# A change to a kernel

A Trainium2 kernel in raw Bass. Each change is traced through the code before it is run; then its result is given, and at the end why.

## The inputs

From the reference program:

~~~python
kernel_name = 'mk_xattn_ffn_d2_seqx_r8_1077e9'
~~~

The reference program's inputs, by name, type and shape:

~~~text
x: float32 [4, 256, 256]
ctx_2048: float32 [4, 1601, 256]
pos_BxS2: int32 [4, 1601]
itok_BxS_4096_4607: int32 [4, 256]
itok_BxS_0_1023: int32 [4, 256]
L0_xattn_Wq: float32 [2048, 256]
L0_xattn_Wk: float32 [512, 256]
L0_xattn_Wv: float32 [512, 256]
L0_xattn_Wo: float32 [256, 2048]
L0_xattn_q_norm_w: float32 [128]
L0_xattn_k_norm_w: float32 [128]
L0_ffn_gate_w: float32 [256, 32]
L0_ffn_w_gate: float32 [32, 256, 176]
L0_ffn_w_up: float32 [32, 256, 176]
L0_ffn_w_down: float32 [32, 176, 256]
L0_ffn_sw_gate: float32 [256, 352]
L0_ffn_sw_up: float32 [256, 352]
L0_ffn_sw_down: float32 [352, 256]
L1_xattn_W_kvc: float32 [256, 64]
L1_xattn_W_dq: float32 [256, 96]
L1_xattn_W_uq: float32 [96, 2048]
L1_xattn_W_qr: float32 [96, 1024]
L1_xattn_W_uk: float32 [64, 2048]
L1_xattn_W_kr: float32 [64, 64]
L1_xattn_W_uv: float32 [64, 2048]
L1_xattn_W_o: float32 [2048, 256]
L1_ffn_gate_w: float32 [256, 768]
L1_ffn_up_w: float32 [256, 768]
L1_ffn_down_w: float32 [768, 256]
L1_ffn_gate_scale: float32 [768]
L1_ffn_up_scale: float32 [768]
L1_ffn_down_scale: float32 [256]
~~~

## The kernel

This version passes the check below. Parts that the changes do not touch are left out, as marked.

~~~python
import concourse.bass as bass
from concourse import mybir
from contextlib import ExitStack
import numpy as np
F32 = mybir.dt.float32
BF16 = mybir.dt.bfloat16
I32 = mybir.dt.int32
U32 = mybir.dt.uint32
F16 = mybir.dt.float16
ALU = mybir.AluOpType
ACT = mybir.ActivationFunctionType
AX = mybir.AxisListType
P = 128
B, S, D = 4, 256, 256
# ... lines 15 to 17 left out
DC = D // P
KVH, REP, HD = 4, 4, 128
NK = S + CTX
KT = -(-NK // P)
KP = KT * P
BANKS = [(k, min(512, NK - k)) for k in range(0, NK, 512)]
NB = len(BANKS)
PAIRS = (KT + 1) // 2
HALF = HD // 2
ROUND = 1.5 * 2 ** 23
TURN = (6.28125, 0.0019340515136718750, 2 * np.pi - 6.28125 - 0.0019340515136718750)
PI_DOWN = float(np.nextafter(np.float32(np.pi), np.float32(0)))
LN_EPS = 1e-5
RMS_EPS = 1e-6
TILES = 2 * REP
# ... lines 33 to 44 left out
SCALE1 = 1.0 / float(np.sqrt(np.float32(HD1 + R1)))
RH = R1 // 2
NSTEP = BLOCKS // STEP_BLOCKS
FI = 768
# ... lines 49 to 72 left out
CHUNKS = [(4 * q, min(4, CT - 4 * q)) for q in range(-(-CT // 4))]
NCH = len(CHUNKS)
SLOTS = [
    ([], [("KV", 0)], [("KV", 1)]),
    ([("AT-", 1)], [("KV", 2)], [("WO-", 1)]),
    ([], [("Q", 0)], [("KV", 3)]),
    ([], [("Q", 1)], [("KV", 4)]),
    ([("KT", 0)], [("KV", 5)], [("KV", 6)]),
    ([("AT", 0)], [("KV", 7)], [("QT", 0)]),
# ... lines 82 to 90 stand in the diff
PER_GROUP = {"KV": PAIRS, "Q": 2, "KT": NB, "QT": 2, "AT": 2, "WO": 2}
ROPE_STEPS = 8
ROPE_STEPS_FIRST = 6
START_JOBS = [("wkv", 0)] + [("ctx", 0, q) for q in range(NCH)] + [("wq", 0), ("wkv", 1), ("wq", 1)]
START_ON_POOL = START_JOBS[1 + NCH:]
JOBS_AT = [((0, 0), ("wo", 0)), ((0, 2), ("wkv", 2)), ((0, 6), ("wq", 2)), ((0, 7), ("wo", 1)),
           ((1, 0), ("ctx", 1, 0)), ((1, 2), ("wkv", 3)), ((1, 6), ("wq", 3)), ((1, 7), ("wo", 2)),
           ((2, 0), ("ctx", 1, 1)), ((2, 2), ("ctx", 1, 2)), ((2, 3), ("ctx", 1, 3)), ((2, 6), ("wo", 3))]
for _b in range(2, B):
# ... lines 100 to 107 left out
def tasks_of(place, prep, first, last):
    found = []
    for kind, n in place:
# ... lines 111 to 113 left out
        elif kind in ("AT", "WO"):
            if not last:
                found.append((kind, n, 0))
        elif prep:
            found.append((kind, n, 1))
    return found
def projected(i, prep):
    return [x for place in SLOTS[i - 1] for x in place if x[0] in ("KV", "Q")] if i and prep else []
def attend(nc, t, x, groups=GROUPS):
    with Scope(nc, "att") as sc:
        kvT = sc.sb("kvT", [P, 2, 2, DC, KP], BF16)
        tab = sc.sb("tab", [P, 2, 2, KT, HALF])
        wkv = sc.sb("wkv", [P, 2, 2, DC, 2 * HD], BF16)
        wq = sc.sb("wq", [P, 2, 2, DC, REP * HD], BF16)
        wo = sc.sb("wo", [P, 2, 2, REP, D], BF16)
        kw, qw, ident = sc.sb("kw", [P, HD]), sc.sb("qw", [P, HD]), sc.sb("ident", [P, P])
        nhalf = sc.sb("nhalf", [P, REP])
        eps = sc.sb("eps", [P, 2, REP])
        kvraw = sc.sb("kvraw", [P, 4, 2, 2 * HD])
        qraw = sc.sb("qraw", [P, 2, REP, HD])
        kss, qss = sc.sb("kss", [P, 4, 2]), sc.sb("qss", [P, 2, REP])
        scaled, cosd, sind = (sc.sb(n, [P, REP, HD]) for n in ("scaled", "cosd", "sind"))
        rs = sc.sb("rs", [P, REP])
        rs_first = sc.sb("rs_first", [P, len(FIRST_ROWS), REP])
        kp = sc.sb("kp", [P, 2 * PAIRS, HD])
        qp = sc.sb("qp", [P, 2, REP, HD])
        K = sc.sb("K", [P, 2, 2, KP], BF16)
        V = sc.sb("V", [P, 2, KT, 2, HD], BF16)
        Q = sc.sb("Q", [P, 2, 2, TILES, P], BF16)
        mx = sc.sb("mx", [P, 2, NB])
        negmax = sc.sb("negmax", [P, 4])
        es = sc.sb("es", [P, 4, NB])
        rsum, rinv = sc.sb("rsum", [P, 4]), sc.sb("rinv", [P, 4])
        prob = sc.sb("prob", [P, 2, KP])
        pT = sc.sb("pT", [P, 2, 2, KT, P], BF16)
        attn = sc.sb("attn", [P, TILES, HD])
        aT = sc.sb("aT", [P, 2, 2, REP, P], BF16)
# ... lines 151 to 156 left out
        pos_i, pos = sc.sb("pos_i", [P, B * KT], I32), sc.sb("pos", [P, B * KT])
# ... lines 158 to 161 left out
        scores = sc.ps("scores", [P, NB * 512])
        pT_ps = [sc.ps(f"pT{i}", [P, 4, P]) for i in range(2)]
        out_ps = sc.ps("out", [P, 2, HD])
        aux = sc.ps("aux", [P, 512])
        flat = windows[:, :, :]
        spare = prob[:, :, :]
        start_from = {("wkv", 0): attn[:, 0:4, :].rearrange("p m d -> p (m d)"), ("wkv", 1): attn[:, 4:8, :].rearrange("p m d -> p (m d)"),
                      ("wq", 0): flat[:, 0, 0:1024], ("wq", 1): flat[:, 1, 0:1024],
# ... lines 170 to 172 left out
        names = ["const", "ident_in", "pad", "kv_done", "kvraw_ready", "vhi_ready", "k_ss", "v_lo", "q_done", "qraw_ready", "q_ss",
# ... lines 174 to 186 left out
        DONE = {"KV": "kv_done", "Q": "q_done", "KT": "kt_done", "QT": "qt_done", "AT": "at_done", "WO": "wo_done"}
        FREE = {"KV": "kvraw_ready", "Q": "qraw_ready", "KT": "kt_lo", "QT": "qt_lo", "AT": "at_lo", "WO": "x_added"}
        def nth(kind, n, g):
            if g == 0 and kind in ("KV", "Q"):
                return [m for k, m in FIRST_GROUP if k == kind].index(n) + 1
            return PER_GROUP[kind] * g + n + 1
        def key_rows(eng, n, g):
            if g > 0:
                eng.wait_ge(s["kp_done"], PAIRS * (g - 1) + n + 1)
            elif g == 0:
                for on, ready in ((FIRST_ON_VECTOR, "kp_vector"), (FIRST_ON_POOL, "kp_pool")):
# ... lines 198 to 203 stand in the diff
                return pT_ps[n][:, :, :].rearrange("p m k -> p (m k)")
            return aux[:, :]
        def pair(j):
            return min(2, KT - 2 * j)
        def quad(i):
            return min(4, KT - 4 * i)
        def each_group(eng, group, tail):
            for g in range(groups):
                group(g, g % 2, g == 0, g + 1 < groups)
            tail(groups)
        def split_from(job):
            kind = job[0]
            return {"wkv": lambda h: t["wkv_l"][:, 512 * h:512 * h + 512], "wq": lambda h: t["wq_l"][:, 1024 * h:1024 * h + 1024],
# ... lines 217 to 223 left out
        def split_to(job, a):
            if job[0] == "ctx":
                k0, m = CHUNKS[job[2]]
                return kvT[:, job[1] % 2, a, :, S + k0 * P:S + (k0 + m) * P]
            par = job[1] % 2
            return {"wkv": wkv[:, par, a, :, :].rearrange("p c n -> p (c n)"), "wq": wq[:, par, a, :, :].rearrange("p c n -> p (c n)"),
                    "wo": wo[:, par, a, :, :].rearrange("p h n -> p (h n)")}[job[0]]
        def store_of(job):
            par = job[1] % 2
            return {"wkv": (t["wkv_s"], wkv[:, par, :, :, :].rearrange("p a c n -> p (a c n)")), "wq": (t["wq_s"], wq[:, par, :, :, :].rearrange("p a c n -> p (a c n)")),
                    "wo": (t["wo_s"], wo[:, par, :, :, :].rearrange("p a h n -> p (a h n)"))}[job[0]]
        def split(job):
            return SPLITS.index(job) + 1
        def tokens(b):
            home = cosd[:, :, :] if b == 0 else flat[:, 1, 0:2 * D].rearrange("p (m d) -> p m d", d=HD)
            return home
        def angles(b):
            home = qp[:, :, :, :].rearrange("p n h d -> p (n h d)")[:, 0:KT * HALF] if b == 0 else flat[:, 0, 0:KT * HALF]
            return home
        with nc.Block() as block:
            @block.sync
            def _(sp):
# ... lines 246 to 303 left out
                for g in range(groups):
                    par, late = g % 2, g + 2
                    if g >= 3 and late < groups:
                        sp.wait_ge(s["kv_done"], nth("KV", PAIRS - 1, g))
                        sp.wait_ge(s["q_done"], nth("Q", 1, g))
                        sp.dma_start(wkv[:, par, :, :, :].rearrange("p a c n -> p (a c n)"), t["wkv_s"][late % KVH]).then_inc(load[par], 16)
                        sp.dma_start(wq[:, par, :, :, :].rearrange("p a c n -> p (a c n)"), t["wq_s"][late % KVH]).then_inc(wq_load[par], 16)
                    if g >= 3 and g + 1 < groups:
                        sp.wait_ge(s["wo_done"], nth("WO", 1, g - 1))
# ... lines 313 to 321 left out
                    if g == 2:
# ... lines 323 to 327 left out
                        sp.dma_start(wq[:, par, :, :, :].rearrange("p a c n -> p (a c n)"), t["wq_s"][late % KVH]).then_inc(wq_load[par], 16)
# ... lines 329 to 333 left out
            def _(pe):
# ... lines 335 to 340 left out
                def context_ready(gt, n):
# ... lines 342 to 347 left out
                    elif n == 0:
                        if gt % KVH == 0:
                            pe.wait_ge(s["xt_lo"], gt // KVH + 1)
                            pe.wait_ge(s["split_lo"], split(("ctx", gt // KVH, NCH - 1)))
                        if gt == 1:
                            pe.wait_ge(s["start_pool"], 2)
                        elif gt < KVH:
                            pe.wait_ge(s["split_lo"], split(("wkv", gt)))
                        else:
                            pe.wait_ge(load[gt % 2], 16 * (gt // 2 - 1))
                def task(kind, n, ahead, g, u):
# ... lines 359 to 370 stand in the diff
                                    last = nc.tensor.matmul(o, kvT[:, bp, a, c, k0:k0 + P], wkv[:, par, w, c, :],
                                                            start=(c, a, w) == (0, 0, 0), stop=(c, a) == (DC - 1, 1))
                    elif kind == "Q":
                        if n == 0:
                            if gt < 2:
                                pe.wait_ge(s["start_pool"], 1 + 2 * gt)
                            elif gt < KVH:
                                pe.wait_ge(s["split_lo"], split(("wq", gt)))
                            else:
# ... lines 380 to 386 stand in the diff
                        for m in range(quad(n)):
                            last = nc.tensor.transpose(bank[:, m * P:(m + 1) * P], kp[:, 4 * n + m, :], ident[:, :])
                    elif kind == "QT":
                        pe.wait_ge(s["qp_done"], nth("Q", n, gt))
                        for m in range(REP):
                            last = nc.tensor.transpose(bank[:, m * P:(m + 1) * P], qp[:, n, m, :], ident[:, :])
                    elif kind == "AT":
                        pe.wait_ge(s["o_done"], TILES * gt + 4 * n + 4)
                        for m in range(REP):
                            last = nc.tensor.transpose(aux[:, m * P:(m + 1) * P], attn[:, 4 * n + m, :], ident[:, :])
                    else:
# ... lines 398 to 402 left out
                        pe.wait_ge(s["at_lo"], nth("AT", n, gt))
                        for m in range(REP):
                            for a, w in ((0, 0), (0, 1), (1, 0)):
                                last = nc.tensor.matmul(aux[:, 0:D], aT[:, n, a, m, :], wo[:, par, w, m, :],
                                                        start=(m, a, w) == (0, 0, 0), stop=(m, a) == (REP - 1, 1))
                    last.then_inc(s[DONE[kind]], 1)
                def turn_tokens(b):
                    aux_free(s["xt_lo"], b + 1)
                    pe.wait_ge(s["xh_ready"], 2 * b + 2)
                    for n in range(2):
                        for c in range(DC):
                            last = nc.tensor.transpose(aux[:, c * S + n * P:c * S + (n + 1) * P], tokens(b)[:, DC * n + c, :], ident[:, :])
                    last.then_inc(s["xt_done"], 1)
                def near_keys(g):
# ... lines 417 to 420 left out
                    for m in range(tiles):
                        at = S + (k0 + m) * P
                        for c in range(DC):
                            for a, w in ((0, 0), (0, 1), (1, 0)):
                                last = nc.tensor.matmul(aux[:, m * ROW:(m + 1) * ROW], kvT[:, b % 2, a, c, at:at + P], wcat[:, w, c, :],
                                                        start=(c, a, w) == (0, 0, 0), stop=(c, a) == (DC - 1, 1))
                    last.then_inc(s["nk_done"], 1)
                def mean_row(b):
                    aux_free(s["mean_ready"], b + 1)
                    pe.wait_ge(s["sums_ready"], b + 1)
                    for c in range(DC):
                        last = nc.tensor.matmul(aux[0:1, 0:KVC], msum[:, c:c + 1], wk32[:, c, :], start=c == 0, stop=c == DC - 1)
                    last.then_inc(s["mean_done"], 1)
                def form_scores(g, u, i):
                    tile = TILES * g + i
                    if i == 0:
                        pe.wait_ge(s["qt_lo"], nth("QT", 1, g))
                    for k, (lo, n) in enumerate(BANKS):
                        if i == 0:
                            pe.wait_ge(s["kt_lo"], nth("KT", k, g))
                        wait(pe, s["exp_done"], NB * (tile - 1) + k + 1)
                        for a, w in ((0, 0), (0, 1), (1, 0)):
                            last = nc.tensor.matmul(scores[:, lo:lo + n], Q[:, u, a, i, :], K[:, u, w, lo:lo + n],
                                                    start=(a, w) == (0, 0), stop=a == 1)
                        last.then_inc(s["qk_done"], 1)
                def turn_probs(tile, i, j):
                    wait(pe, s["exp_done"], NB * tile + j + 1)
                    wait(pe, s["pt_lo"], NB * tile + j - 1)
# ... lines 449 to 452 left out
                def apply_values(tile, i, j, g, par):
                    if i == 0 and j == 0:
                        pe.wait_ge(s["v_lo"], PAIRS * (g + 1))
# ... lines 456 to 459 left out
                    pe.wait_ge(s["pt_lo"], NB * tile + j + 1)
                    for m in range(quad(j)):
                        k = 4 * j + m
                        for a, w in ((0, 0), (0, 1), (1, 0)):
                            last = nc.tensor.matmul(out_ps[:, i % 2, :], pT[:, i % 2, a, k, :], V[:, par, k, w, :],
                                                    start=(k, a, w) == (0, 0, 0), stop=(k, a) == (KT - 1, 1))
                    if j == NB - 1:
                        last.then_inc(s["pv_done"], 1)
                def slot(i, g, u, first, prep, last):
# ... lines 469 to 484 left out
                    for x_ in ahead:
                        task(*x_, g, u)
# ... lines 487 to 491 left out
                    for x_ in amid:
                        task(*x_, g, u)
# ... lines 494 to 496 left out
                    for x_ in behind:
                        task(*x_, g, u)
# ... lines 499 to 503 left out
                for kind, n in FIRST_GROUP:
                    if kind == "XT":
                        turn_tokens(0)
                    else:
                        task(kind, n, 0, 0, 0)
                each_group(pe, lambda g, u, first, prep: [slot(i, g, u, first, prep, False) for i in range(TILES)],
                           lambda g: [slot(i, g, 0, False, False, True) for i in range(3)])
            def halves(kind, n, gt, par):
                if kind == "KT":
                    return [K[:, par, a, 512 * n:512 * n + P * quad(n)] for a in range(2)]
                if kind == "QT":
                    return [Q[:, par, a, REP * n:REP * n + REP, :].rearrange("p h q -> p (h q)") for a in range(2)]
                return [aT[:, n, a, :, :].rearrange("p h q -> p (h q)") for a in range(2)]
            def rope(eng, order, kind, n, g, par, first=False):
                linked = s["rope_first" if first else "rope"]
                bp = g // KVH % 2
                if first:
                    base = ROPE_STEPS_FIRST * order
                elif g == 0:
                    base = ROPE_STEPS * FIRST_ON_POOL.index((kind, n))
                else:
                    base = ROPE_STEPS * (len(FIRST_ON_POOL) + len(POOL_ORDER) * (g - 1) + order)
                def step(k):
                    eng.wait_ge(linked, base + k)
                if kind == "KV":
                    m, raw_, weight, ss, out = pair(n), kvraw[:, n % 4, :, 0:HD], kw, kss[:, n % 4, :], kp[:, 2 * n:2 * n + pair(n), :]
                    cos, sin = (tab[:, bp, a, 2 * n:2 * n + m, :] for a in range(2))
                    shape = [P, m, HALF]
                    eng.wait_ge(s["kvraw_ready"], nth("KV", n, g))
                else:
                    m, raw_, weight, ss, out = REP, qraw[:, n, :, :], qw, qss[:, n, :], qp[:, n, :, :]
                    shape = [P, m, HALF]
                    cos, sin = (tab[:, bp, a, n:n + 1, :].to_broadcast(shape) for a in range(2))
                    eng.wait_ge(s["qraw_ready"], nth("Q", n, g))
                if first:
                    a, b, c = (prob[:, 0, k * REP * HD:k * REP * HD + m * HD].rearrange("p (m d) -> p m d", d=HD) for k in range(3))
                else:
                    a, b, c = scaled[:, 0:m, :], cosd[:, 0:m, :], sind[:, 0:m, :]
                eng.tensor_tensor(a, raw_[:, 0:m, :], weight[:, :].unsqueeze(1).to_broadcast([P, m, HD]), ALU.mult).then_inc(linked, 1)
# ... lines 543 to 545 left out
                eng.tensor_tensor(c[:, :, 0:HALF], a[:, :, HALF:HD], sin, ALU.mult).then_inc(linked, 1)
                eng.tensor_tensor(c[:, :, HALF:HD], a[:, :, 0:HALF], sin, ALU.mult).then_inc(linked, 1)
                scale = rs_first[:, FIRST_ON_VECTOR.index((kind, n)), 0:m] if first else rs[:, 0:m]
                if not first:
                    eng.wait_ge(s["k_ss" if kind == "KV" else "q_ss"], nth(kind, n, g))
                    eng.tensor_tensor(scale, ss[:, 0:m], eps[:, 0 if kind == "KV" else 1, 0:m], ALU.add).then_inc(linked, 1)
                step(3)
                eng.tensor_tensor(b[:, :, 0:HALF], b[:, :, 0:HALF], c[:, :, 0:HALF], ALU.subtract).then_inc(linked, 1)
                if not first:
                    step(5)
                    eng.tensor_tensor(scale, scale, nhalf[:, 0:m], ALU.pow).then_inc(linked, 1)
                else:
                    step(4)
                    eng.wait_ge(s["norm_first"], 2 * FIRST_ON_VECTOR.index((kind, n)) + 2)
                eng.tensor_tensor(b[:, :, HALF:HD], b[:, :, HALF:HD], c[:, :, HALF:HD], ALU.add).then_inc(linked, 1)
                step(ROPE_STEPS_FIRST if first else ROPE_STEPS)
                if kind == "KV":
                    wait(eng, s["kt_done"], nth("KT", n // 2, g - 1))
                else:
                    wait(eng, s["qt_done"], nth("QT", n, g - 1))
                eng.tensor_tensor(out, b, scale.unsqueeze(2).to_broadcast([P, m, HD]), ALU.mult)\
                    .then_inc(s["qp_done" if kind == "Q" else "kp_done" if g else "kp_vector" if first else "kp_pool"], 1)
            @block.scalar
            def _(act):
                def task(kind, n, ahead, g, u):
                    gt = g + ahead
                    par = (u + ahead) % 2
                    if kind == "WO":
                        return
# ... lines 575 to 581 stand in the diff
                        elif gt:
                            key_rows(act, n + 4, gt - 1)
                            wait(act, s["v_lo"], nth("KV", n + 4, gt - 1))
# ... lines 585 to 594 stand in the diff
                        if n == 0:
                            wait(act, s["pv_done"], TILES * (gt - 1))
                        act.wait_ge(s["kvraw_ready"], nth("KV", n, gt))
                        nc.scalar.activation(V[:, par, 2 * n:2 * n + m, 0, :], kvraw[:, n % 4, 0:m, HD:2 * HD], ACT.Copy).then_inc(s["vhi_ready"], 1)
                def probs_high(tile, i, j):
                    act.wait_ge(s["pt_done"], NB * tile + j + 1)
                    m = quad(j)
                    nc.scalar.activation(pT[:, i % 2, 0, 4 * j:4 * j + m, :], pT_ps[j % 2][:, 0:m, :], ACT.Copy).then_inc(s["pt_hi"], 1)
                def exponent(tile, i, k):
# ... lines 604 to 606 left out
                    nc.scalar.activation(prob[:, i % 2, lo:lo + n], scores[:, lo:lo + n], ACT.Exp, bias=negmax[:, i % 4:i % 4 + 1],
                                         scale=1.0, accum_out=es[:, i % 4, k:k + 1]).then_inc(s["exp_done"], 1)
                def output(tile, i):
                    act.wait_ge(s["pv_done"], tile + 1)
                    act.wait_ge(s["rinv_ready"], tile + 1)
                    nc.scalar.activation(attn[:, i, :], out_ps[:, i % 2, :], ACT.Copy, scale=rinv[:, i % 4:i % 4 + 1]).then_inc(s["o_done"], 1)
                def high(job, home, done):
                    src, dst = staged(job, home), split_to(job, 0)
                    if job[0] != "ctx":
                        nc.scalar.activation(dst, src, ACT.Copy).then_inc(done, 1)
                        return
                    for c in range(DC):
                        last = nc.scalar.activation(dst[:, c, :], src[:, c, :], ACT.Copy, accum_out=csum[:, job[1] % 2, c, job[2]:job[2] + 1])
                    last.then_inc(done, 1)
                def start_high(j):
                    act.wait_ge(start_in[j], 16)
                    high(START_JOBS[j], start_from[START_JOBS[j]], s["start_hi"])
                def split_high(j):
# ... lines 625 to 628 left out
                    elif job[0] == "wo":
                        if job[1] >= 2:
                            act.wait_ge(s["wo_done"], nth("WO", 1, job[1] - 2))
# ... lines 632 to 635 left out
                def tokens_high(b):
                    act.wait_ge(s["xt_done"], b + 1)
                    wait(act, s["nk_done"], NCH * (b - 1))
                    nc.scalar.activation(kvT[:, b % 2, 0, :, 0:S], aux[:, :].rearrange("p (c k) -> p c k", c=DC), ACT.Copy).then_inc(s["xt_hi"], 1)
# ... lines 640 to 643 left out
                def sines(b):
# ... lines 645 to 647 left out
                    nc.scalar.activation(cosines, cosines, ACT.Sin, bias=halfpi[:, 0:1], scale=-1.0).then_inc(s["trig_ready"], 1)
                def near_raw(g):
# ... lines 650 to 652 left out
                    nc.scalar.activation(raw[:, 0:m, :], aux[:, 0:m * ROW].rearrange("p (m n) -> p m n", n=ROW), ACT.Copy).then_inc(s["nk_raw"], 1)
                def mean_row(b):
                    act.wait_ge(s["mean_done"], b + 1)
                    wait(act, s["mean_out"], 16 * b)
                    nc.scalar.activation(mean[:, 0:KVC], aux[0:1, 0:KVC], ACT.Copy, scale=1.0 / CTX).then_inc(s["mean_ready"], 1)
                def slot(i, g, u, first, prep, last):
# ... lines 659 to 666 left out
                    for kind, n in projected(i, prep):
                        values_high(kind, n, g + 1, 1 - u)
                    if not last:
# ... lines 670 to 676 left out
                        if at == TURN_AT and b + 1 < B:
                            tokens_high(b + 1)
# ... lines 679 to 682 left out
                    for x_ in ahead:
                        task(*x_, g, u)
# ... lines 685 to 691 left out
                        exponent(tile, i, 1)
                    for x_ in amid:
                        task(*x_, g, u)
                    if not last:
                        exponent(tile, i, 2)
                        exponent(tile, i, 3)
                    for x_ in behind:
                        task(*x_, g, u)
                for j in (1, 0, 2, 5):
# ... lines 701 to 722 stand in the diff
                each_group(act, lambda g, u, first, prep: [slot(i, g, u, first, prep, False) for i in range(TILES)],
                           lambda g: [slot(i, g, 0, False, False, True) for i in range(3)])
            @block.vector
            def _(dve):
                def task(kind, n, ahead, g, u):
                    gt = g + ahead
                    par = (u + ahead) % 2
                    if kind in ("KV", "Q"):
                        return
                    if kind == "WO":
                        dve.wait_ge(s["wo_done"], nth("WO", n, gt))
                        tile = 2 * (gt // KVH) + n
                        nc.vector.tensor_tensor(x[:, tile, :], aux[:, 0:D], x[:, tile, :], ALU.add).then_inc(s["x_added"], 1)
                    else:
                        hi, lo = halves(kind, n, gt, par)
                        dve.wait_ge(s[kind.lower() + "_hi"], nth(kind, n, gt))
                        nc.vector.tensor_tensor(lo, bank_of(kind, n, gt)[:, 0:hi.shape[-1]], hi, ALU.subtract).then_inc(s[kind.lower() + "_lo"], 1)
                def raw_rows(kind, n, gt, par):
# ... lines 741 to 755 stand in the diff
                                                                  ALU.mult, ALU.mult, accum_out=qss[:, n, q:q + 1])
                        last.then_inc(s["q_ss"], 1)
                def row_max(tile, i):
                    for k, (lo, n) in enumerate(BANKS):
                        dve.wait_ge(s["qk_done"], NB * tile + k + 1)
                        nc.vector.reduce_max(mx[:, i % 2, k:k + 1], scores[:, lo:lo + n], AX.X).then_inc(s["bank_max"], 1)
                    dve.wait_ge(s["bank_max"], NB * tile + NB)
                    nc.vector.tensor_reduce(negmax[:, i % 4:i % 4 + 1], mx[:, i % 2, :], AX.X, ALU.max, negate=True).then_inc(s["negmax_ready"], 1)
                def row_sum(tile, i):
                    dve.wait_ge(s["exp_done"], NB * tile + NB)
# ... lines 766 to 768 left out
                def probs_low(tile, i, j):
                    dve.wait_ge(s["pt_hi"], NB * tile + j + 1)
# ... lines 771 to 777 left out
                def start_low(j):
                    job = START_JOBS[j]
                    dve.wait_ge(s["start_hi"], j + 1)
                    hi, lo, src = split_to(job, 0), split_to(job, 1), staged(job, start_from[job])
                    nc.vector.tensor_tensor(lo, src, hi, ALU.subtract).then_inc(s["start_vector"], 1)
                def tokens_low(b):
                    dve.wait_ge(s["xt_hi"], b + 1)
                    nc.vector.tensor_tensor(kvT[:, b % 2, 1, :, 0:S], aux[:, :].rearrange("p (c k) -> p c k", c=DC), kvT[:, b % 2, 0, :, 0:S],
                                            ALU.subtract).then_inc(s["xt_lo"], 1)
# ... lines 787 to 800 left out
                def trig_step(b, k):
# ... lines 802 to 805 left out
                    if k == 0:
                        if b >= 2:
                            key_rows(dve, PAIRS - 1, KVH * (b - 1) - 1)
                            dve.wait_ge(s["qp_done"], nth("Q", 1, KVH * (b - 1) - 1))
                        ins = V_.tensor_tensor(angle.rearrange("p (k f) -> p k f", f=HALF), pos[:, b * KT:(b + 1) * KT].unsqueeze(2).to_broadcast([P, KT, HALF]),
                                               invf[:, :].unsqueeze(1).to_broadcast([P, KT, HALF]), ALU.mult)
                    elif k == 1:
                        ins = V_.tensor_scalar(turns, angle, 1 / (2 * np.pi), None, ALU.mult)
                    elif k == 2:
                        ins = V_.tensor_scalar(turns, turns, ROUND, -ROUND, ALU.add, ALU.add)
                    elif k < 6:
# ... lines 817 to 820 left out
                def first_rows():
# ... lines 822 to 824 left out
                    nc.vector.tensor_scalar(segt[:, :], segt[:, :], 0.0, float(CTX - 1 + LOOKBACK), ALU.max, ALU.min).then_inc(s["row_ready"], 1)
                    dve.wait_ge(s["row_ready"], 2)
                    for b in range(B):
                        tiles = slice(b * TT // B, (b + 1) * TT // B)
                        nc.vector.tensor_scalar(first_row[:, tiles], segt[:, tiles], float(b * TAB_ROWS), None, ALU.add).then_inc(s["row_ready"], 1)
                def slot(i, g, u, first, prep, last):
# ... lines 831 to 838 left out
                    for x_ in ahead:
                        task(*x_, g, u)
# ... lines 841 to 846 left out
                    for x_ in amid + behind:
                        task(*x_, g, u)
# ... lines 849 to 851 left out
                    if b + 1 < B:
# ... lines 853 to 856 left out
                        if at == TURN_AT:
                            tokens_low(b + 1)
                        for k in TRIG_AT.get(at, ()):
# ... lines 860 to 864 left out
                    if (g, i) == (3, 3):
                        first_rows()
                dve.wait_ge(s["pad"], 7)
                token_stats(0)
                dve.wait_ge(s["small_in"], 32)
                nc.vector.tensor_copy(pos[:, :], pos_i[:, :]).then_inc(s["pos_ready"], 1)
                dve.wait_ge(s["pos_ready"], 1)
                for k in range(3):
                    trig_step(0, k)
# ... lines 874 to 891 stand in the diff
                dve.wait_ge(s["wcat_hi"], 2)
                nc.vector.tensor_tensor(wcat[:, 1, :, 0:KVC], wk32[:, :, :], wcat[:, 0, :, 0:KVC], ALU.subtract).then_inc(s["wcat_lo"], 1)
                nc.vector.tensor_tensor(wcat[:, 1, :, KVC:ROW], out_ps[:, :, 0:R1], wcat[:, 0, :, KVC:ROW], ALU.subtract).then_inc(s["wcat_lo"], 1)
                each_group(dve, lambda g, u, first, prep: [slot(i, g, u, first, prep, False) for i in range(TILES)],
                           lambda g: [slot(i, g, 0, False, False, True) for i in range(3)])
            @block.gpsimd
            def _(pool):
                def prep(g, par):
                    pool.wait_ge(s["trig_ready"], 2 * (g // KVH + 1))
                    for order, (kind, n) in enumerate(POOL_ORDER):
                        rope(pool, order, kind, n, g, par)
# ... lines 903 to 905 left out
                def start_low(j):
                    job = START_JOBS[j]
                    pool.wait_ge(s["start_hi"], j + 1)
                    hi, lo, src = split_to(job, 0), split_to(job, 1), staged(job, start_from[job])
                    nc.gpsimd.tensor_tensor(lo, src, hi, ALU.subtract).then_inc(s["start_pool"], 1)
# ... lines 911 to 925 left out
                nc.gpsimd.memset(eps[:, 1, :], RMS_EPS * HD).then_inc(s["pad"], 1)
# ... lines 927 to 934 left out
                for kind, n in FIRST_ROWS:
                    if (kind, n) in FIRST_ON_POOL:
                        rope(pool, 0, kind, n, 0, 0)
                        continue
                    order = FIRST_ON_VECTOR.index((kind, n))
                    ss, m = (kss[:, n % 4, :], pair(n)) if kind == "KV" else (qss[:, n, :], REP)
                    scale = rs_first[:, order, 0:m]
                    pool.wait_ge(s["k_ss" if kind == "KV" else "q_ss"], nth(kind, n, 0))
                    nc.gpsimd.tensor_tensor(scale, ss[:, 0:m], eps[:, 0 if kind == "KV" else 1, 0:m], ALU.add).then_inc(s["norm_first"], 1)
                    pool.wait_ge(s["norm_first"], 2 * order + 1)
                    nc.gpsimd.tensor_tensor(scale, scale, nhalf[:, 0:m], ALU.pow).then_inc(s["norm_first"], 1)
# ... lines 946 to 996 left out
def normalize(nc, t, name, x, hhl, h32=None, loads=(), rows=None, kept=None, rows_out=None):
    with Scope(nc, name) as sc:
# ... lines 999 to 1003 left out
        with nc.Block() as block:
# ... lines 1005 to 1028 left out
            def _(act):
                for n in range(TT):
                    act.wait_ge(s["t_done"], n + 1)
                    if h32 is not None:
                        nc.scalar.activation(h32[:, :, n * P:(n + 1) * P], ps[n % 4][:, :, :], ACT.Copy).then_inc(s["t_lo"], 1)
                        continue
                    nc.scalar.activation(hhl[:, 0, :, n * P:(n + 1) * P], ps[n % 4][:, :, :], ACT.Copy).then_inc(s["t_hi"], 1)
# ... lines 1036 to 1051 left out
def route(nc, t, x, h32, sel, selb, gates, wabs, wvo, loads):
    with Scope(nc, "route") as sc:
# ... lines 1054 to 1068 left out
        with nc.Block() as block:
# ... lines 1070 to 1090 left out
            def _(act):
                act.wait_ge(s["step"], 1)
                nc.scalar.activation(sig[:, :, :], logit[:, :, :], ACT.Sigmoid).then_inc(s["sig_ready"], 1)
                for i in range(2):
                    act.wait_ge(s["a_done"], i + 1)
                    nc.scalar.activation(wabs[:, 8 * i:8 * i + 8, :], a_ps[i][0:QC, :].rearrange("p (m k) -> p m k", m=8), ACT.Copy).then_inc(s["a_used"], 1)
                for h in range(H1):
                    act.wait_ge(s["a_done"], h + 3)
                    nc.scalar.activation(wvo[KVC * (h % 2):KVC * (h % 2) + KVC, h // 2, :], a_ps[(h + 2) % 4][0:KVC, 0:D], ACT.Copy).then_inc(s["a_used"], 1)
            @block.vector
            def _(dve):
# ... lines 1102 to 1109 left out
                def choose(vals, n, k, width, out):
# ... lines 1111 to 1116 left out
                    link(V.tensor_scalar(few[:, :], few[:, :], -1.0, float(k), ALU.mult, ALU.add))
# ... lines 1118 to 1144 left out
def experts(nc, t, x, wabs, wvo, wq):
    with Scope(nc, "moe") as sc:
# ... lines 1147 to 1156 left out
        wq_flat = wq[:, :, :].rearrange("p k n -> p (k n)")
# ... lines 1158 to 1173 left out
        names = ["w8_in", "const_in", "shared_in", "ident_in", "zero_out", "ones_set", "pad_set", "cast_done",
                 "rank_done", "count_done", "tiles_ready", "base_done", "begun_ready", "expert_done", "expert_ready", "index",
# ... lines 1176 to 1196 left out
        with nc.Block() as block:
# ... lines 1198 to 1253 left out
                    nc.tensor.matmul(base_ps, tiles_of[:, :], cast[0:E_ALL, CONST["before"]], start=True, stop=True)
# ... lines 1255 to 1314 left out
            def _(act):
# ... lines 1316 to 1319 left out
                def rows_turned(i):
                    act.wait_ge(s["xt_done"], i + 1)
                    wait(act, s["up_done"], SHARED + i - 2)
                    nc.scalar.activation(xT[:, i % 3, :, :], xt_ps[i % 2][:, 0:DC * P].rearrange("p (c n) -> p c n", c=DC), ACT.Copy).then_inc(s["xt_sb"], 1)
                def result(i):
                    act.wait_ge(s["y_done"], SHARED + i + 1)
                    wait(act, stored[i % YRING], 16 * (i // YRING))
                    nc.scalar.activation(ysb[:, i % YRING, :], y_ps[i % 2][:, 0:D], ACT.Copy).then_inc(s["y_sb"], 1)
# ... lines 1328 to 1335 left out
            def _(dve):
                V = nc.vector
                steps = [0]
                def link(ins):
                    steps[0] += 1
                    ins.then_inc(s["index"], 1)
                    dve.wait_ge(s["index"], steps[0])
                def wide(ap):
                    return ap.to_broadcast([P, TT, E_ALL])
                def tiles_and_slots():
# ... lines 1346 to 1363 left out
                    link(V.scalar_tensor_tensor(lane_no[:, :, :], tile_no[:, :, :], -float(P), slot[:, :, :], ALU.mult, ALU.add))
                    dve.wait_ge(s["expert_done"], 1)
                    V.tensor_scalar(expert_of[:, :], expert_ps[0:1, :], float(E_ALL - 1), None, ALU.min).then_inc(s["expert_ready"], 1)
# ... lines 1367 to 1376 left out
                def token_table():
                    dve.wait_ge(s["table_part"], TT)
                    V.tensor_scalar(token_row[:, :], token_ps[:, 0:NSLOT], float(EMPTY), None, ALU.add).then_inc(s["table_ready"], 1)
                    link(V.tensor_scalar(turn_no[:, :], token_ps[:, NSLOT:2 * NSLOT], float(TOK), float(UNUSED), ALU.mult, ALU.add))
                    link(V.scalar_tensor_tensor(spare[:, :], turn_no[:, :], float(UNUSED), const[:, CONST["spare"]], ALU.is_equal, ALU.mult))
                    link(V.tensor_tensor(turn_no[:, :], turn_no[:, :], spare[:, :], ALU.add))
                    link(V.tensor_scalar(spare[:, :], token_ps[:, 0:NSLOT], 0.0, float(EMPTY), ALU.is_lt, ALU.mult))
# ... lines 1384 to 1431 left out
                for j in range(JOBS + 2):
                    if j < TT:
                        hot(j)
                    elif j < JOBS:
# ... lines 1436 to 1455 left out
def window_attention(nc, t, x, hhl, wabs, wvo):
    with Scope(nc, "win") as sc:
# ... lines 1458 to 1498 left out
        with nc.Block() as block:
# ... lines 1500 to 1586 left out
            def _(act):
                act.wait_ge(s["in_"], 160)
                nc.scalar.activation(wdq[:, 0, :, :], wdq32[:, :, :], ACT.Copy).then_inc(s["w_hi"], 1)
                for i, w in enumerate((wabs, wqr32, wqt32)):
                    nc.scalar.activation(parts[i][:, 0, :, :], w[:, :, :], ACT.Copy).then_inc(s["parts_hi"], 1)
                for f in range(HB):
                    act.wait_ge(s["qc_done"], f + 1)
                    nc.scalar.activation(qc[:, 0, f * SPAN:(f + 1) * SPAN], b8[f][0:QC, :], ACT.Copy).then_inc(s["qc_hi"], 1)
                for q in range(JOBS_Q):
                    f, hp = divmod(q, PAIR_HEADS)
                    act.wait_ge(s["r_done"], 2 * q + 1)
                    for par in range(2):
                        nc.scalar.activation(qT[0:KVC, f * SPAN:(f + 1) * SPAN, 2 * hp + par], b8[q % 2][KVC * par:KVC * par + KVC, :], ACT.Copy).then_inc(s["n_copied"], 1)
                def copy_keys(n):
                    act.wait_ge(s["kt_done"], n + 1)
                    wait(act, s["sc_done"], n - 1)
                    nc.scalar.activation(keyT[:, n % 2, :, :].rearrange("p m k -> p (m k)"), b8[n % 2][:, 0:STEP_BLOCKS * BK], ACT.Copy).then_inc(s["kt_ready"], 1)
# ... lines 1604 to 1606 left out
                def copy_weights(n):
                    act.wait_ge(s["pt_done"], n + 1)
                    wait(act, s["o_done"], n - 1)
                    nc.scalar.activation(prT[:, n % 2, :, :].rearrange("p m k -> p (m k)"), b8[4 + n % 2][0:BK + 1, :], ACT.Copy).then_inc(s["pt_ready"], 1)
                def copy_out(n):
# ... lines 1612 to 1616 left out
                    for e in range(2):
                        nc.scalar.activation(ol[KVC * e:KVC * e + KVC, tile % 2, :, t0:t0 + STEP_BLOCKS * BQ], src[:, e, :, :], ACT.Copy).then_inc(s["o_used"], 1)
# ... lines 1619 to 1630 left out
            def _(pool):
# ... lines 1632 to 1635 left out
                for q in range(JOBS_Q):
                    f, hp = divmod(q, PAIR_HEADS)
                    pool.wait_ge(s["cs_ready"], 2 * q + 2)
                    for par in range(2):
                        if vector_adds(q, par):
                            continue
# ... lines 1642 to 1651 left out
            def _(dve):
# ... lines 1653 to 1668 left out
                def mask(k):
                    if k == 0:
                        link(V.tensor_copy(seg[:, :], seg_i[:, :]))
                    elif k == 1:
                        link(V.tensor_tensor(key[:, :, :], seg[:, :].unsqueeze(2).to_broadcast(wide), place[:, :].unsqueeze(1).to_broadcast(wide), ALU.add))
                    elif k == 2:
                        link(V.tensor_scalar(bad[:, :, :], key[:, :, :], 0.0, NEG, ALU.is_lt, ALU.mult))
                    elif k == 3:
                        link(V.tensor_scalar(key[:, :, :], key[:, :, :], float(CTX - 1), NEG, ALU.is_gt, ALU.mult))
# ... lines 1678 to 1732 left out
def feed_forward(nc, t, x, hhl, wq):
    with Scope(nc, "ffn") as sc:
# ... lines 1735 to 1744 left out
        with nc.Block() as block:
# ... lines 1746 to 1772 left out
            def _(act):
                act.wait_ge(s["in_"], 32)
                for f in range(STEPS):
                    for k in range(FC + 1):
                        q = FC * f + k
                        if k < FC:
                            act.wait_ge(s["up_done"], 2 * q + 1)
                            wait(act, s["h_done"], q - 1)
                            nc.scalar.activation(silu[:, q % 2, :], up_ps[2 * (q % 2)][:, :], ACT.Silu, scale=scales[:, 0, k:k + 1]).then_inc(s["silu_done"], 1)
                        if k:
                            act.wait_ge(s["h_done"], q)
                            nc.scalar.activation(hs[:, 0, k - 1, f * SPAN:(f + 1) * SPAN], h[:, (q - 1) % 2, :], ACT.Copy).then_inc(s["h_hi"], 1)
# ... lines 1785 to 1806 left out
def program(nc, t):
# ... lines 1808 to 1817 left out
    with Scope(nc, "all") as top:
        x = top.sb("x", [P, TT, D])
        attend(nc, t, x)
        with Scope(nc, "rest") as rest:
            hhl = rest.sb("hhl", [P, 2, DC, TOK], BF16)
            wq = rest.sb("wq", [P, 3, DC * FI], BF16)
# ... lines 1824 to 1827 left out
def layout(i):
# ... lines 1829 to 1835 left out
    wq = np.asarray(i["L0_xattn_Wq"]).T.reshape(DC, P, KVH, REP * HD).transpose(1, 2, 0, 3)
# ... lines 1837 to 1911 left out
~~~

## The check

Each version is built for the chip and then run in the instruction-level simulator with its race detector on. The run must end, and the outputs must be finite and agree with the reference within bounds. A version can fail by a data race, a semaphore race, a deadlock, NaN or inf, wrong values, a read of memory that it has not written, or a refusal by the build. The simulator fills memory that was never written with NaN and refuses most reads of bytes that still belong to an earlier tile.

## Change 1, to the kernel above

~~~diff
--- before.py
+++ after.py
@@ -82,9 +82,10 @@
     ([("KT", 1)], [("WO", 0)], [("QT", 1)]),
     ([("KT", 2)], [("KT", 3)], []),
 ]
-FIRST_GROUP = [("KV", 1), ("XT", 0), ("KV", 0), ("KV", 2), ("Q", 0), ("KV", 3), ("KV", 4), ("Q", 1), ("KV", 5), ("KV", 6),
-               ("KV", 7), ("QT", 0), ("QT", 1), ("KT", 0), ("KT", 1), ("KT", 2), ("KT", 3)]
-FIRST_ON_POOL = [("KV", 0), ("KV", 3), ("KV", 5)]
+FIRST_GROUP = [("XT", 0), ("KV", 1), ("KV", 2), ("KV", 0), ("Q", 0), ("KV", 3), ("KV", 4), ("KV", 5), ("Q", 1), ("KV", 6),
+               ("KV", 7), ("KT", 0), ("QT", 0), ("KT", 1), ("QT", 1), ("KT", 2), ("KT", 3)]
+FIRST_ON_POOL = [("KV", 2), ("KV", 3), ("KV", 6)]
+FIRST_LOWS = [("KV", 7), ("KT", 0), ("QT", 0)]
 FIRST_ROWS = [x for x in FIRST_GROUP if x[0] in ("KV", "Q")]
 FIRST_ON_VECTOR = [x for x in FIRST_ROWS if x not in FIRST_ON_POOL]
 POOL_ORDER = [("KV", 0), ("KV", 1), ("KV", 2), ("Q", 0), ("KV", 3), ("Q", 1), ("KV", 4), ("KV", 5), ("KV", 6), ("KV", 7)]
@@ -198,6 +199,9 @@
                     keys = [m for k, m in on if k == "KV"]
                     wait(eng, s[ready], max([keys.index(j) + 1 for j in range(n + 1) if j in keys], default=0))
         def bank_of(kind, n, g):
+            if g == 0 and kind in ("KV", "Q"):
+                k = FIRST_ROWS.index((kind, n)) % NB
+                return scores[:, 512 * k:512 * k + 512]
             if g == 0 and kind == "KT":
                 return scores[:, 512 * n:512 * n + 512]
             if g == 0 and kind == "QT":
@@ -359,12 +363,19 @@
                     gt = g + ahead
                     par, bp = (u + ahead) % 2, gt // KVH % 2
                     bank = bank_of(kind, n, gt)
-                    if gt or kind not in ("KT", "QT"):
+                    if gt:
                         aux_free(s[FREE[kind]], nth(kind, n, gt))
+                    elif kind in ("KV", "Q"):
+                        k = FIRST_ROWS.index((kind, n)) - NB
+                        if k >= 0:
+                            pe.wait_ge(s[FREE[FIRST_ROWS[k][0]]], nth(*FIRST_ROWS[k], 0))
+                    elif kind == "KT":
+                        pe.wait_ge(s["kvraw_ready"], PAIRS)
+                        pe.wait_ge(s["qraw_ready"], 2)
                     if kind == "KV":
                         context_ready(gt, n)
                         for m in range(pair(n)):
-                            o = aux[:, m * 256:(m + 1) * 256]
+                            o = bank[:, m * 256:(m + 1) * 256]
                             k0 = (2 * n + m) * P
                             for c in range(DC):
                                 for a, w in ((0, 0), (0, 1), (1, 0)):
@@ -380,7 +391,7 @@
                                 pe.wait_ge(wq_load[par], 16 * (gt // 2 - 1))
                         for c in range(DC):
                             for a, w in ((0, 0), (0, 1), (1, 0)):
-                                last = nc.tensor.matmul(aux[:, :], kvT[:, bp, a, c, n * P:(n + 1) * P], wq[:, par, w, c, :],
+                                last = nc.tensor.matmul(bank, kvT[:, bp, a, c, n * P:(n + 1) * P], wq[:, par, w, c, :],
                                                         start=(c, a, w) == (0, 0, 0), stop=(c, a) == (DC - 1, 1))
                     elif kind == "KT":
                         key_rows(pe, min(2 * n + 1, PAIRS - 1), gt)
@@ -575,7 +586,7 @@
                     act.wait_ge(s[DONE[kind]], nth(kind, n, gt))
                     if kind == "KV":
                         m = pair(n)
-                        bank = aux[:, :].rearrange("p (m k) -> p m k", m=2)
+                        bank = bank_of(kind, n, gt).rearrange("p (m k) -> p m k", m=2)
                         if n >= 4:
                             key_rows(act, n - 4, gt)
                             wait(act, s["v_lo"], nth("KV", n - 4, gt))
@@ -585,10 +596,21 @@
                         nc.scalar.activation(kvraw[:, n % 4, 0:m, :], bank[:, 0:m, :], ACT.Copy).then_inc(s["kvraw_ready"], 1)
                     elif kind == "Q":
                         wait(act, s["qp_done"], nth("Q", n, gt - 1) if gt else 0)
-                        nc.scalar.activation(qraw[:, n, :, :].rearrange("p h d -> p (h d)"), aux[:, :], ACT.Copy).then_inc(s["qraw_ready"], 1)
+                        nc.scalar.activation(qraw[:, n, :, :].rearrange("p h d -> p (h d)"), bank_of(kind, n, gt), ACT.Copy).then_inc(s["qraw_ready"], 1)
                     else:
                         hi, _ = halves(kind, n, gt, par)
                         nc.scalar.activation(hi, bank_of(kind, n, gt)[:, 0:hi.shape[-1]], ACT.Copy).then_inc(s[kind.lower() + "_hi"], 1)
+                def squares(kind, n):
+                    if kind == "KV":
+                        act.wait_ge(s["kvraw_ready"], nth(kind, n, 0))
+                        for q in range(pair(n)):
+                            last = nc.scalar.activation(kp[:, 2 * n + q, :], kvraw[:, n % 4, q, 0:HD], ACT.Square, scale=float(HD) ** -0.5, accum_out=kss[:, n % 4, q:q + 1])
+                        last.then_inc(s["k_ss"], 1)
+                    elif kind == "Q":
+                        act.wait_ge(s["qraw_ready"], nth(kind, n, 0))
+                        for q in range(REP):
+                            last = nc.scalar.activation(qp[:, n, q, :], qraw[:, n, q, :], ACT.Square, accum_out=qss[:, n, q:q + 1])
+                        last.then_inc(s["q_ss"], 1)
                 def values_high(kind, n, gt, par):
                     if kind == "KV":
                         m = pair(n)
@@ -701,22 +723,22 @@
                     job = START_JOBS[j]
                     act.dma_start(staged(job, start_from[job]), split_from(job)).then_inc(start_in[j], 16)
                 act.wait_ge(s["pad"], 7)
-                start_high(0)
-                start_high(1)
-                start_high(2)
+                for j in range(3):
+                    start_high(j)
+                tokens_high(0)
+                for j in range(3, 6):
+                    start_high(j)
                 absolute(0)
                 sines(0)
-                start_high(3)
-                start_high(4)
-                after = {("XT", 0): [5], ("KV", 6): [6], ("KV", 7): [7]}
+                after = {("KV", 6): 6, ("KV", 7): 7}
                 for kind, n in FIRST_GROUP:
                     if kind == "XT":
-                        tokens_high(0)
-                    else:
-                        task(kind, n, 0, 0, 0)
-                        values_high(kind, n, 0, 0)
-                    for j in after.get((kind, n), ()):
-                        start_high(j)
+                        continue
+                    task(kind, n, 0, 0, 0)
+                    squares(kind, n)
+                    values_high(kind, n, 0, 0)
+                    if (kind, n) in after:
+                        start_high(after[kind, n])
                 act.wait_ge(s["wkr_done"], 1)
                 nc.scalar.activation(wcat[:, 0, :, 0:KVC], wk32[:, :, :], ACT.Copy).then_inc(s["wcat_hi"], 1)
                 nc.scalar.activation(wcat[:, 0, :, KVC:ROW], out_ps[:, :, 0:R1], ACT.Copy).then_inc(s["wcat_hi"], 1)
@@ -741,15 +763,16 @@
                     if kind == "KV":
                         m = pair(n)
                         dve.wait_ge(s["kvraw_ready"], nth("KV", n, gt))
-                        for q in range(m):
-                            k_rows = kvraw[:, n % 4, q, 0:HD]
-                            last = nc.vector.scalar_tensor_tensor(kp[:, 2 * n + q, :], k_rows, 1.0 / HD, k_rows,
-                                                                  ALU.mult, ALU.mult, accum_out=kss[:, n % 4, q:q + 1])
-                        last.then_inc(s["k_ss"], 1)
+                        if gt:
+                            for q in range(m):
+                                k_rows = kvraw[:, n % 4, q, 0:HD]
+                                last = nc.vector.scalar_tensor_tensor(kp[:, 2 * n + q, :], k_rows, 1.0 / HD, k_rows,
+                                                                      ALU.mult, ALU.mult, accum_out=kss[:, n % 4, q:q + 1])
+                            last.then_inc(s["k_ss"], 1)
                         dve.wait_ge(s["vhi_ready"], nth("KV", n, gt))
                         nc.vector.tensor_tensor(V[:, par, 2 * n:2 * n + m, 1, :], kvraw[:, n % 4, 0:m, HD:2 * HD], V[:, par, 2 * n:2 * n + m, 0, :],
                                                 ALU.subtract).then_inc(s["v_lo"], 1)
-                    elif kind == "Q":
+                    elif kind == "Q" and gt:
                         dve.wait_ge(s["qraw_ready"], nth("Q", n, gt))
                         for q in range(REP):
                             last = nc.vector.scalar_tensor_tensor(qp[:, n, q, :], qraw[:, n, q, :], 1.0, qraw[:, n, q, :],
@@ -874,18 +897,17 @@
                 normalise(0)
                 for k in range(3, TRIG_STEPS):
                     trig_step(0, k)
-                for j in range(3):
+                for j in range(2):
+                    start_low(j)
+                tokens_low(0)
+                for j in range(2, 5):
                     start_low(j)
                 dve.wait_ge(s["const"], 32)
-                after = {("KV", 1): 3, ("KV", 0): 4}
-                for kind, n in FIRST_GROUP:
-                    if kind == "XT":
-                        tokens_low(0)
-                        continue
+                order = [it for it in FIRST_GROUP if it[0] in ("KV", "Q") and it not in FIRST_LOWS] + FIRST_LOWS[1:] + FIRST_LOWS[:1]
+                order += [it for it in FIRST_GROUP if it[0] in ("KT", "QT") and it not in FIRST_LOWS]
+                for kind, n in order:
                     task(kind, n, 0, 0, 0)
                     raw_rows(kind, n, 0, 0)
-                    if (kind, n) in after:
-                        start_low(after[kind, n])
                     if (kind, n) in FIRST_ON_VECTOR:
                         dve.wait_ge(s["trig_ready"], 2)
                         rope(dve, FIRST_ON_VECTOR.index((kind, n)), kind, n, 0, 0, first=True)
~~~

### Trace

1. Hunks in order.
 - Constants: new FIRST_GROUP order, with XT first; FIRST_ON_POOL becomes KV2, KV3, KV6; FIRST_LOWS is new.
 - `bank_of`: group-0 KV and Q get `scores` bank `FIRST_ROWS.index % NB`.
 - PE `task`: the guard on `aux_free` becomes `if gt:`, with new waits for group-0 KV/Q and KT.
 - PE matmul outputs: KV and Q write `bank` instead of `aux`.
 - ACT `task`: KV and Q read `bank_of`.
 - ACT `squares`: new; writes `kp`, `kss`, `qp`, `qss`, increments `k_ss`, `q_ss`.
 - ACT prologue: tokens_high and start_high reordered.
 - DVE `raw_rows`: squares only when `gt`.
 - DVE prologue: start_low 0 to 4 first, then an order with KT0 and QT0 before KV7.

2. Orders. FIRST_ROWS is KV1, KV2, KV0, Q0, KV3, KV4, KV5, Q1, KV6, KV7, at indices 0 to 9. With NB = 4 the banks are 0,1,2,3,0,1,2,3,0,1. FIRST_ON_VECTOR is KV1, KV0, Q0, KV4, KV5, Q1, KV7. KV ranks by `nth` are KV1=1, KV2=2, KV0=3, KV3=4, KV4=5, KV5=6, KV6=7, KV7=8. ACT follows the same sequence, so the counts agree.

3. Is a scores bank reused before ACT has copied it? Index 4 (KV3, bank 0) has k=0 and waits `kvraw_ready` >= 1, the copy of KV1. Index 7 (Q1, bank 3) has k=3 and waits `qraw_ready` >= 1, the copy of Q0. Index 9 (KV7, bank 1) has k=5 and waits `kvraw_ready` >= 5, KV4. KT0 then waits `kvraw_ready` >= PAIRS and `qraw_ready` >= 2, so every row bank has been copied. The banks are ordered by those lines.

4. Is `kvraw`/`kss` slot reuse ordered now that ACT writes `kss`? KV4 reuses slot 0. `key_rows(act, 0, 0)` waits `kp_vector` >= 2, which is KV1 and KV0 roped; the KV0 rope waited on `norm_first`, which Pool raised after reading `kss`. `v_lo` >= 3 covers the values. KV6 waits `kp_vector` >= 2, `kp_pool` >= 1 and `v_lo` >= 2; KV7 waits `kp_pool` >= 2 and `v_lo` >= 4. That is ordered.

5. `squares` dumps into `kp` and `qp`, later overwritten by rope. A vector rope waits `norm_first`, which follows Pool's wait on `k_ss` or `q_ss`; a Pool rope waits `k_ss` itself. `scale=float(HD) ** -0.5` under Square gives x²/HD, equal to the old 1/HD product. `squares` waits on `kvraw_ready` before reading ACT's own write. The `angles(0)` home is `qp`; ACT writes it after `sines(0)` on its own strict FIFO queue. The body of sines is left out.

6. Can `k_ss` be met by different increments? ACT gives 1 to 8, and DVE gives 9 on only after `kvraw_ready` >= 9, which ACT raises after all its squares. The increments are ordered.

7. Deadlock in the prologue? PE turns XT first, waiting `xh_ready` from DVE's normalise. ACT runs start_high 0 to 2 and then tokens_high, waiting `xt_done`. DVE runs start_low 0 and 1, needing `start_hi` >= 2, then tokens_low. DVE then takes KV1 … KV6, KT0, QT0, KV7. KT0 on DVE waits `kt_hi`; ACT does it after KV7, whose waits (`kp_pool` >= 2, `v_lo` >= 4) do not need DVE's KV7. PE's KT0 needs `kp_vector` >= 2 only, and QT0 needs Q0's rope, already done. KT3 needs `kp_vector` >= 5 and `kp_pool` >= 3, all issued before it. No cycle appears.

8. DVE's first ropes use `prob[:, 0, 0:1536]` as scratch, while staged jobs may live in `spare`, whose use is partly left out. start_low 0 to 4 now precede every rope, so the ctx jobs are all consumed on DVE before then, and ACT has read them before `start_hi` >= 5.

9. The guard itself. Before, the condition `gt or kind not in ("KT", "QT")` made every AT and WO call `aux_free`. Now it is `if gt:`, then KV/Q, then KT. Which AT or WO tasks have gt = 0? `tasks_of` appends `(kind, n, 0)` for AT and WO, so ahead is 0 and in group 0 gt = g + ahead = 0. These are not the prologue: SLOTS places AT0 in slot 5 and WO0 in slot 6. The printed branches for them still write aux: `nc.tensor.transpose(aux[:, m * P:...` and `nc.tensor.matmul(aux[:, 0:D], ...`. They meet none of the three arms, so they neither wait for aux to be free nor pass their FREE pair (`at_lo`, `x_added`). The body of `aux_free` is left out, but a call that is not made can give no order.

10. Does some other wait cover them? Take slot 6 of group 0: `([("KT", 1)], [("WO", 0)], [("QT", 1)])`. KT1 and QT1 have ahead 1, gt = 1, and use aux. PE runs KT1 ahead, WO0 amid, QT1 behind. WO0 waits `at_lo` >= 1, which concerns AT0 in slot 5, not the reads of KT1.

11. Next, WO0 to QT1. DVE reads `aux[:, 0:D]` in `tensor_tensor(x..., aux[:, 0:D], ...)` and then raises `x_added`. PE's QT1 waits `qp_done` >= 4, raised by Pool, whose rope has no wait on `x_added`. Its `aux_free` was not preceded by a WO0 call, so the pair in force is KT1's `kt_lo`. Could the unseen PE lines 494 to 496 between amid and behind supply the order through another DVE product? DVE runs `for x_ in amid + behind` in one loop: between WO0's add and QT1's subtract it issues nothing. A DVE product issued after QT1's subtract cannot be awaited by PE before QT1 without a cycle, and earlier products do not show the add is complete. ACT returns at once for WO. Only an explicit `x_added` wait would do, and none is printed there.

12. So PE may write the aux bank while DVE reads it. The Trainium skill's page on PSUM says a TensorE write and a VectorE read in one bank × quadrant are not arbitrated, raise `PSUM_COLLISION` and give wrong data. AT0 to KV7 in slot 5 has the same gap: KV7's `aux_free` no longer knows `at_lo`, though unseen waits there may cover it. If "AT-"/"WO-" carry ahead -1 (line left out), AT1 and WO1 in slot 1 of group 1 also have gt = 0.

13. Weighing: the prologue's banks, counts and reuse hold as printed. The fault is the widened exemption on `aux_free`, which drops AT and WO of group 0. It leaves accesses to the aux bank without order on every schedule, and the race detector should report it ahead of any wrong value. Deadlock is not expected from it, since for AT and WO only waits are lost. The forecast is a data race on aux, PSUM, in group 0.

Verdict before the run: it fails with a data race (chance of passing: 6 in 100).

### Result

The version failed with a data race.

~~~text
PsumBankConflict: PSUM bank conflict (core 0): PE WRITE(att_aux) and the earlier Activation READ(att_aux) both use PSUM bank 7, partitions 0-31, and nothing orders them: the earlier instruction is Activation instruction #132 and engine PE is only synchronized with Activation instructions through #129.
Prior Instruction I-15472 : ACT Activation wait:S[att_at_done]>=1 out=[dt.bfloat16@att_aT_set:[[2048, 128], [1, 512]]] in=[dt.float32@att_aux_set:[[512, 128], [1, 512]], 0, 1, 0] func=ActivationFunctionType.Copy  update:S[att_at_hi]++1
Current Instruction I-1039 :  PE Matmult wait:S[att_kvraw_ready]>=15 out=[dt.float32@att_aux_set:[[512, 128], [1, 256]]] in=[dt.bfloat16@att_wkv_set+1024:[[2048, 128], [1, 256]], dt.bfloat16@att_kvT_set+1792:[[15360, 128], [1, 128]]] start_tensor_calc=True stop_tensor_calc=False tile_size=(128, 128) tile_position=(0, 0) 
~~~

## Trying a fix

Steps 9 and 12 found it. ACT instruction #132 is the `at_hi` copy of group 0's AT0, which reads `att_aux`. The PE matmul waiting for `att_kvraw_ready` >= 15 is KV7 of group 1: its `aux_free` holds KV6's pair, 8 + 7, because AT0 with `gt` = 0 skipped the call.

~~~diff
--- before.py
+++ after.py
@@ -364,5 +364,5 @@
                     par, bp = (u + ahead) % 2, gt // KVH % 2
                     bank = bank_of(kind, n, gt)
-                    if gt:
+                    if gt or kind in ("AT", "WO"):
                         aux_free(s[FREE[kind]], nth(kind, n, gt))
                     elif kind in ("KV", "Q"):
~~~

Every AT and WO of group 0 registers `at_lo` or `x_added` again, so KV7 and QT1 wait for the real last reader of `aux`, as before the change. Group-0 KV, Q, KT and QT stay off `aux`, and the first later user likely waits for `xt_lo` >= 1. The waits restored existed before, so a new deadlock is unlikely. The main risk is a second fault in later groups that the early stop hid. Chance of passing: 86 in 100.

The patched version passed the check.

The run confirms the cause and the one-line patch; the patched version was not run on a chip. It cures the fault and adds no order beyond what the earlier kernel had for AT and WO. It gives up no part of the change: group-0 KV and Q keep their `scores` banks. That `aux_free` holds the previous pair, and the forecast's `xt_lo` >= 1, rest on left-out lines. The WO half of the guard was not tested alone.

## Why change 1 failed

The PSUM page of the Trainium skill gives the rule: a TensorE write against a ScalarE read of one bank × quadrant at the same time collides and mostly gives the reader wrong data, so a run on the chip could go wrong too. Before the change, `kind not in ("KT", "QT")` kept AT and WO inside the call. The `at_lo` that AT0 registered is raised by DVE after `at_hi`, so it covered both readers.

The trace in hindsight. The forecast was right. Step 9 decided it, finding that group-0 AT and WO match none of the three arms. The pair that the message names, AT0 then KV7, stands in step 12, hedged with "unseen waits there may cover it"; the result settles that they do not. Step 11 developed WO0 then QT1 instead: likely the same gap, not run, and it rested on left-out lines; the patched version restores WO's call too. Step 12's remark on "AT-" and "WO-" also rests on a left-out line.

Step 7 is false in "PE's KT0 needs `kp_vector` >= 2 only": the new arm also makes it wait `kvraw_ready` >= 8 and `qraw_ready` >= 2. Its finding of no cycle stands, since ACT raises those before its KT0. The bank and count checks of steps 2 to 4 recount correctly.

To carry over. When a guard on a buffer-release call is rewritten for some task kinds, list every kind that can reach it with each index value, and check that each one still writing the shared buffer waits for the buffer's earlier readers, and that the next writer waits for its own readers, through this call or through another wait.
